# A change to a kernel

A Trainium2 kernel in Tile. Each change is traced through the code before it is run; then its result is given, and at the end why.

## The inputs

From the reference program:

~~~python
kernel_name = 'mk_xattn_seq_d1_seqx_r2_879c67'
_drawn_inputs = setup_inputs
def setup_inputs(seed: int=0):
    np.random.seed(seed)
    _w = jnp.asarray
    def _rec_inputs():
        import jax
        import jax.numpy as jnp
        _rk = jax.random.key(seed)
        x = 7.22e-05 + 1 * jax.random.normal(jax.random.fold_in(_rk, 1), (32, 256, 1024), jnp.float32)
        _lenS = 256 - jax.random.randint(jax.random.fold_in(_rk, 7), (32,), 0, max(1, 256 // 4) + 1, jnp.int32)
        _lenS2 = 256 - jax.random.randint(jax.random.fold_in(_rk, 8), (32,), 0, max(1, 256 // 4) + 1, jnp.int32)
        _ctx_2048P = jax.random.normal(jax.random.fold_in(_rk, 11), (32, 16, 1024), jnp.float32)
        _ctx_2048c = jax.random.dirichlet(jax.random.fold_in(_rk, 511), 0.3 * jnp.ones((16,), jnp.float32), (32, 256))
        _ctx_2048t = jnp.einsum('bsk,bkd->bsd', _ctx_2048c, _ctx_2048P)
        _ctx_2048t = _ctx_2048t * jax.lax.rsqrt(jnp.mean(jnp.square(_ctx_2048t)) + 1e-12) * 0.953939
        ctx_2048 = 4.13588e-05 + 0.999923 * (_ctx_2048t + 0.3 * jax.random.normal(jax.random.fold_in(_rk, 611), (32, 256, 1024), jnp.float32))
        return (x, ctx_2048)
    x, ctx_2048 = _rec_inputs()
    def _L0_xattn_setup():
        import jax, jax.numpy as jnp
        import numpy as np
        B, C, N = (8, 256, 1024)
        key = jax.random.key(seed)
        ks = jax.random.split(key, 7)
        s = 1.0 / np.sqrt(C)
        return {'x': jax.random.normal(ks[0], (B, C, N), dtype=jnp.float32), 'y': jax.random.normal(ks[1], (B, C, N), dtype=jnp.float32), 'w_qk': jax.random.normal(ks[2], (C, C), dtype=jnp.float32) * s, 'w_v': jax.random.normal(ks[3], (C, C), dtype=jnp.float32) * s, 'b_v': jax.random.normal(ks[4], (C,), dtype=jnp.float32) * s, 'w_t': jax.random.normal(ks[5], (C, C), dtype=jnp.float32) * s, 'b_t': jax.random.normal(ks[6], (C,), dtype=jnp.float32) * s}
    _L0_xattn_all = _L0_xattn_setup()
    _L0_xattn_in = {k: v for k, v in _L0_xattn_all.items() if k in ('w_qk', 'w_v', 'b_v', 'w_t', 'b_t')}
    del _L0_xattn_all
    return {'x': x, 'ctx_2048': ctx_2048, 'L0_xattn_w_qk': _L0_xattn_in['w_qk'], 'L0_xattn_w_v': _L0_xattn_in['w_v'], 'L0_xattn_b_v': _L0_xattn_in['b_v'], 'L0_xattn_w_t': _L0_xattn_in['w_t'], 'L0_xattn_b_t': _L0_xattn_in['b_t']}
def setup_inputs(seed=0):
    import zlib
    import numpy as np
    out = dict(_drawn_inputs(seed))
    spreads = {}
    factors = {}
    for name, (base, spread) in spreads.items():
        noise = np.random.default_rng([zlib.crc32(name.encode()), seed]).standard_normal(out[name].shape)
        drawn = base * np.exp(spread * noise) if base else spread * noise
        out[name] = jnp.asarray(drawn.astype(out[name].dtype))
    for name, factor in factors.items():
        out[name] = (out[name] * factor).astype(out[name].dtype)
    return out
~~~

## The kernel

This version passes the check below.

~~~python
from contextlib import ExitStack, nullcontext
import concourse.bass as bass
import concourse.tile as tile
from concourse import mybir
from concourse.bass import ts
from concourse.masks import make_identity
from concourse._compat import with_exitstack
F32 = mybir.dt.float32
F32R = mybir.dt.float32r
AF = mybir.ActivationFunctionType
ALU = mybir.AluOpType
AX = mybir.AxisListType
@with_exitstack
def kernel_body(
    ctx: ExitStack,
    tc: tile.TileContext,
    x: bass.AP,
    y: bass.AP,
    w_qk: bass.AP,
    w_v: bass.AP,
    b_v: bass.AP,
    w_t: bass.AP,
    b_t: bass.AP,
    out: bass.AP,
):
    nc = tc.nc
    B, C, N = x.shape
    P = 128
    KC = C // P
    NT = N // P
    MB = 512
    MH = N // MB
    HT = NT // 2
    EPS = 1e-7
    G32 = 32
    NG = P // G32
    NB = N // G32
    UP = 4096.0
    FORMS = 3
    HIGH, LOW, REST = range(FORMS)
    ORDER = (HIGH, REST, LOW)
    const = ctx.enter_context(tc.tile_pool(name="const", bufs=1))
    ps_m = ctx.enter_context(tc.tile_pool(name="ps_m", bufs=1, space=bass.MemoryType.PSUM))
    one = ctx.enter_context(tc.tile_pool(name="one", bufs=1))
    yp = ctx.enter_context(tc.tile_pool(name="yp", bufs=3))
    ep = ctx.enter_context(tc.tile_pool(name="ep", bufs=3))
    rawp = ctx.enter_context(tc.tile_pool(name="rawp", bufs=4))
    sp = ctx.enter_context(tc.tile_pool(name="sp", bufs=4))
    class InOrder:
        def __init__(self, engine):
            self.engine = engine
            self.last = None
        def __getattr__(self, name):
            def call(*args, **kwargs):
                behind = nullcontext() if self.last is None else tc.issue_after(self.last.ins)
                with behind:
                    self.last = getattr(self.engine, name)(*args, **kwargs)
                return self.last
            return call
    pe, dve, act, pool = (InOrder(g) for g in (nc.tensor, nc.vector, nc.scalar, nc.gpsimd))
    load = nc.sync.dma_start
    banks = ps_m.tile([P, 8, MB], F32, name="banks")
    def pair(j):
        return banks[:, 2 * j : 2 * j + 2]
    def flat(p):
        return p.rearrange("p h m -> p (h m)")
    def value(v):
        return v.bitcast(F32)
    def accumulate(into, from_):
        return pool.dma_start(into, from_, accum_op=ALU.add)
    stage = one.tile([P, KC, N], F32, tag="z", name="stage")
    def two(j):
        return stage.rearrange("p k n -> p (k n)")[:, 2 * j * C : 2 * (j + 1) * C].rearrange(
            "p (k c) -> p k c", k=KC
        )
    wqk, wv, wt = two(0), two(1), two(2)
    ident = two(3)[:, 0, :P]
    bt = two(3)[:, 0, P : P + KC].rearrange("p (k o) -> p k o", o=1)
    bv = two(3)[:, 1]
    for k, start in enumerate((load, act.dma_start)):
        start(wqk[:, k], w_qk[ts(k, P)])
    def raw(name):
        return rawp.tile([P, N], F32, tag="raw", name=name)
    def raw_x(name, b, k, by=load):
        to = raw(f"{name}_{b}_{k}")
        by(to, x[b, ts(k, P)])
        return to
    def y_half(b, half):
        return y[b].rearrange("(k p) n -> p k n", p=P)[:, :, ts(half, MB)]
    x0 = [raw_x("x", 0, k) for k in range(KC)]
    load(wt, w_t.rearrange("(k p) c -> p k c", p=P))
    few = const.tile([P, P], F32, name="few")
    dve.memset(few, 0.0)
    parts = const.tile([P, NB, NG + 1], F32, name="parts")
    dve.memset(parts[:, :, NG], EPS)
    sc = const.tile([P, NB, 1], F32, name="sc")
    ubias = const.tile([P, KC, 1], F32, name="ubias")
    xbias = const.tile([P, KC, 1], F32, name="xbias")
    for _ in range(5):
        pe.matmul(banks[:, 7, :P], few, few, start=True, stop=True)
    make_identity(nc, ident)
    work = one.tile([P, 4, KC * C], F32, tag="xe", name="work")
    def area(j):
        return work[:, j].rearrange("p (k c) -> p k c", k=KC)
    class Weights:
        def __init__(self, name, p, by, d):
            self.forms = const.tile([P, FORMS, KC, C], F32R, name=name)
            self.p, self.by, self.d = p, by, d
            self.h, self.l, self.r = (self.forms[:, j] for j in range(FORMS))
        def high(self, at=slice(0, KC)):
            act.mul(self.h[:, at], self.p[:, at], self.by)
        def minus_high(self):
            dve.scalar_tensor_tensor(self.d, self.p, self.by, value(self.h), ALU.mult, ALU.subtract)
        def low(self):
            act.mul(self.l, self.d, UP)
        def rest(self):
            dve.scalar_tensor_tensor(self.r, self.p, self.by, value(self.l), ALU.mult, ALU.subtract)
    def matmul(into, lhs, rhs, start, stop):
        pe.matmul(into, lhs, rhs, start=start, stop=stop, skip_group_check=True)
    class Queries:
        def __init__(self, q):
            self.b, self.half = divmod(q, MH)
            self.from_ = raw(f"y_{self.b}_{self.half}").rearrange("p (k n) -> p k n", k=KC)
            load(self.from_, y_half(self.b, self.half))
        def high(self):
            self.f = yp.tile([P, FORMS, KC, MB], F32R, tag="yf", name=f"yf_{self.b}_{self.half}")
            act.copy(self.f[:, HIGH], self.from_)
        def minus(self):
            act.mul(self.f[:, REST], value(self.f[:, HIGH]), -1.0)
        def rest(self):
            accumulate(self.f[:, REST], y_half(self.b, self.half))
        def scaled(self):
            act.mul(self.f[:, LOW], value(self.f[:, HIGH]), 1.0 / UP)
        def low(self):
            accumulate(value(self.f[:, LOW]), value(self.f[:, REST]))
    class Right:
        def __init__(self, p, forms):
            self.p = flat(p)
            self.forms = forms
        def high(self):
            act.mul(self.forms[0], self.p, 1.0 / UP)
        def low(self):
            dve.scalar_tensor_tensor(
                self.forms[1], value(self.forms[0]), -UP, self.p, ALU.mult, ALU.add
            )
        def rest(self):
            dve.scalar_tensor_tensor(
                self.forms[2], self.p, 1.0 / UP, value(self.forms[1]), ALU.mult, ALU.subtract
            )
    class Batch:
        def __init__(self, b):
            self.b = b
            self.at = b % 2
            self.row, self.ef, self.uf = {}, {}, []
        def load_x(self):
            self.xr = [raw_x("x", self.b, k) for k in range(KC)]
        def x_high(self, k):
            if k == 0:
                self.xf = one.tile([P, FORMS, KC, N], F32R, tag="xf", name=f"xf_{self.b}")
            act.copy(self.xf[:, HIGH, k], self.xr[k])
        def x_rest(self, k):
            pool.tensor_tensor(
                self.xf[:, REST, k], self.xr[k], value(self.xf[:, HIGH, k]), ALU.subtract
            )
        def x_scaled(self, k):
            act.mul(self.xf[:, LOW, k], value(self.xf[:, HIGH, k]), 1.0 / UP)
        def x_low(self, k):
            accumulate(value(self.xf[:, LOW, k]), value(self.xf[:, REST, k]))
        def channels(self, p, w, i):
            for h in range(MH):
                for j in ORDER:
                    for k in range(KC):
                        matmul(
                            p[:, h],
                            w[:, j, k, ts(i, P)],
                            self.xf[:, j, k, ts(h, MB)],
                            j == ORDER[0] and k == 0,
                            j == ORDER[-1] and k == KC - 1,
                        )
        def keys(self, i):
            if i == 0:
                self.gf = one.tile([P, FORMS, KC, N], F32R, tag="gf", name=f"gf_{self.b}")
            p = pair((self.at + i) % 2)
            self.channels(p, gw.forms, i)
            return Right(p, [self.gf[:, j, i] for j in range(FORMS)])
        def first_keys(self, j, k):
            if not hasattr(self, "gf"):
                self.gf = one.tile([P, FORMS, KC, N], F32R, tag="gf", name=f"gf_{self.b}")
            for i in range(KC):
                for h in range(MH):
                    matmul(
                        pair(i)[:, h],
                        gw.forms[:, j, k, ts(i, P)],
                        self.xf[:, j, k, ts(h, MB)],
                        j == ORDER[0] and k == 0,
                        j == ORDER[-1] and k == KC - 1,
                    )
            return [Right(pair(i), [self.gf[:, f, i] for f in range(FORMS)]) for i in range(KC)]
        def values(self, q):
            p = pair(2 if q else 3 if self.b == 0 else self.at)
            for t in range(HT):
                for j in ORDER:
                    for k in range(KC):
                        matmul(
                            p[:, t // 2, ts(t % 2, C)],
                            self.xf[:, j, k, ts(q * HT + t, P)],
                            vw.forms[:, j, k],
                            t % 2 == 0 and j == ORDER[0] and k == 0,
                            j == ORDER[-1] and k == KC - 1,
                        )
            u = one.tile([P, FORMS, HT * C], F32R, tag=f"uf{q}", name=f"uf_{self.b}_{q}")
            self.uf.append(u)
            return Right(p, [u[:, j] for j in range(FORMS)])
        def straight(self, c, to=3):
            self.channels(pair(to), tw, c)
            self.x_from = pair(to)
        def straight_out(self, c, halves=None):
            if not hasattr(self, "xe"):
                self.xe = one.tile([P, KC, N], F32, tag="xe", name=f"xe_{self.b}")
            at = slice(0, MH) if halves is None else halves
            act.activation(
                self.xe[:, c].rearrange("p (h m) -> p h m", h=MH)[:, at],
                self.x_from[:, at],
                AF.Identity,
                bias=xbias[:, c],
                scale=1.0,
            )
        def place(self, n):
            return pair((self.at + 1 + n) % 2)
        def energy(self, n, halves=range(MH)):
            p = self.place(n)
            yf = ys[self.b * MH + n // HT].f
            for h in halves:
                for j in ORDER:
                    for k in range(KC):
                        matmul(
                            p[:, h],
                            yf[:, j, k, ts(n % HT, P)],
                            self.gf[:, j, k, ts(h, MB)],
                            j == ORDER[0] and k == 0,
                            j == ORDER[-1] and k == KC - 1,
                        )
        def lowest(self, n):
            low = sp.tile([P, 1], F32, tag="nm", name=f"nm_{self.b}_{n}")
            dve.tensor_reduce(low, flat(self.place(n)), AX.X, ALU.min)
            self.row[n] = low
        def exp(self, n):
            rs = sp.tile([P, 1], F32, tag="rs", name=f"rs_{self.b}_{n}")
            p = flat(self.place(n))
            act.activation(p, p, AF.Exp, bias=self.row[n], scale=-1.0, accum_out=rs)
            self.row[n] = rs
        def recip(self, n):
            ri = sp.tile([P, 1], F32, tag="ri", name=f"ri_{self.b}_{n}")
            dve.reciprocal(ri, self.row[n])
            self.row[n] = ri
        def high(self, n, h):
            if n not in self.ef:
                self.ef[n] = ep.tile([P, FORMS, N], F32R, tag="ef", name=f"ef_{self.b}_{n}")
            act.mul(self.ef[n][:, HIGH, ts(h, MB)], self.place(n)[:, h], self.row[n])
        def rest(self, n, h):
            f = self.ef[n][:, :, ts(h, MB)]
            dve.scalar_tensor_tensor(
                f[:, REST], self.place(n)[:, h], self.row[n], value(f[:, HIGH]), ALU.mult, ALU.subtract
            )
        def scaled(self, n):
            act.mul(self.ef[n][:, LOW], value(self.ef[n][:, HIGH]), 1.0 / UP)
        def low(self, n):
            f = self.ef[n]
            pool.tensor_tensor(f[:, LOW], value(f[:, LOW]), value(f[:, REST]), ALU.add)
        def share(self, n, halves=range(MH)):
            p, ri = self.place(n), self.row[n]
            if n == 0:
                self.acc = one.tile([P, N], F32, tag="acc", name=f"acc_{self.b}")
            for h in halves:
                a = self.acc[:, ts(h, MB)]
                if n == 0:
                    dve.tensor_scalar(a, p[:, h], ri, None, ALU.mult)
                else:
                    dve.scalar_tensor_tensor(a, p[:, h], ri, a, ALU.mult, ALU.add)
        def forms(self, n):
            for h in range(MH):
                self.high(n, h)
                self.rest(n, h)
            self.scaled(n)
            self.low(n)
        def attention(self, n, parts=None):
            u = self.uf[n // HT][:, :, ts(n % HT, C)]
            for c, h in parts or [(c, h) for c in range(KC) for h in range(MH)]:
                for j in ORDER:
                    matmul(
                        pair(2 + c)[:, h],
                        u[:, j, ts(c, P)],
                        self.ef[n][:, j, ts(h, MB)],
                        n == 0 and j == ORDER[0],
                        n == NT - 1 and j == ORDER[-1],
                    )
        def columns(self):
            dve.tensor_reduce(
                parts[:, :, 0],
                self.acc.rearrange("p (j r) -> p j r", r=G32),
                AX.X,
                ALU.add,
                apply_transpose=True,
            )
        def inverse(self):
            def moved(out_, in_):
                dve.tensor_reduce(out_, in_.unsqueeze(2), AX.X, ALU.add)
            s = sc[:, :, 0]
            for a in range(1, NG):
                moved(parts[:G32, :, a], parts[ts(a, G32), :, 0])
            dve.tensor_reduce(s[:G32], parts[:G32], AX.X, ALU.add)
            dve.reciprocal(s[:G32], s[:G32])
            moved(s[G32 : 2 * G32], s[:G32])
            moved(s[2 * G32 :], s[: 2 * G32])
            rc = one.tile([P, NB, G32], F32, tag="rc", name=f"rc_{self.b}")
            self.rc = rc.rearrange("p j r -> p (j r)")
            dve.transpose(self.rc, sc.to_broadcast([P, NB, G32]))
        def divided(self, c):
            if c == 0:
                self.z = one.tile([P, KC, N], F32, tag="z", name=f"z_{self.b}")
            dve.scalar_tensor_tensor(
                self.z[:, c], flat(pair(2 + c)), ubias[:, c], self.rc, ALU.add, ALU.mult
            )
        def joined(self, c):
            pool.tensor_tensor(self.z[:, c], self.z[:, c], self.xe[:, c], ALU.add)
        def relu(self, c):
            act.activation(self.z[:, c], self.z[:, c], AF.Relu)
        def load_out(self):
            self.xo = [raw_x("xo", self.b, c) for c in range(KC)]
        def put(self, c):
            pool.tensor_tensor(self.z[:, c], self.z[:, c], self.xo[c], ALU.add)
            load(out[self.b, ts(c, P)], self.z[:, c])
        def end_sum(self, c):
            pool.tensor_tensor(self.xo[c], self.xo[c], self.xe[:, c], ALU.add)
        def end_least(self, c):
            act.mul(self.xe[:, c], self.xe[:, c], -1.0)
        def finish(self, c, h):
            if c == 0 and h == 0:
                self.z = one.tile([P, KC, N], F32, tag="z", name=f"z_{self.b}")
            at = ts(h, MB)
            p, zh, xh = pair(2 + c)[:, h], self.z[:, c, at], self.xo[c][:, at]
            final = (c, h) == (KC - 1, MH - 1)
            dve.scalar_tensor_tensor(p, p, ubias[:, c], self.rc[:, at], ALU.add, ALU.mult)
            dve.tensor_tensor(zh, p, self.xe[:, c, at], ALU.max)
            (dve if final else pool).tensor_tensor(zh, zh, xh, ALU.add)
            load(out[self.b, ts(c, P), at], zh)
    def square(into, left, right):
        for i in range(KC):
            for k in range(KC):
                matmul(
                    into[:, i, :C], left[:, k, ts(i, P)], right[:, k], k == 0, k == KC - 1
                )
    ys = {}
    cur = Batch(0)
    load(wv, w_v.rearrange("(k p) c -> p k c", p=P))
    ys[0] = Queries(0)
    load(bv, b_v.rearrange("(o c) -> o c", o=1).to_broadcast([P, C]))
    ys[1] = Queries(1)
    load(bt, b_t.rearrange("(k p o) -> p k o", p=P, o=1))
    square(pair(2), wqk, wqk)
    cur.xf = one.tile([P, FORMS, KC, N], F32R, tag="xf", name="xf_0")
    cur.xr = x0
    xh, xl, xd = (cur.xf[:, j] for j in (HIGH, LOW, REST))
    def x_rest(k):
        dve.tensor_tensor(xd[:, k], x0[k], value(xh[:, k]), ALU.subtract)
    def x_low(k):
        dve.scalar_tensor_tensor(
            xl[:, k], value(xh[:, k]), 1.0 / UP, value(xd[:, k]), ALU.mult, ALU.add
        )
    gw = Weights("gw", pair(2)[:, :, :C], -UP, area(0))
    dve.tensor_copy(xh[:, 0], x0[0])
    x_rest(0)
    for k in range(KC):
        gw.high(ts(k, 1))
    act.copy(xh[:, 1], x0[1])
    gw.minus_high()
    cur.first_keys(HIGH, 0)
    gw.low()
    x_rest(1)
    gw.rest()
    for i in range(KC):
        for k in range(KC):
            pe.transpose(banks[:, 6, i * C + k * P : i * C + (k + 1) * P], wt[:, k, ts(i, P)], ident)
    wtT = one.tile([P, N], F32, tag="acc", name="wtT")[:, : KC * C]
    act.copy(wtT, banks[:, 6])
    cur.first_keys(HIGH, 1)
    x_low(0)
    square(pair(3), wv, wtT.rearrange("p (k c) -> p k c", k=KC))
    cur.first_keys(REST, 0)
    vw = Weights("vw", pair(3)[:, :, :C], -UP, area(1))
    vw.high()
    cur.first_keys(REST, 1)
    x_low(1)
    vw.minus_high()
    product = area(3)
    dve.tensor_tensor(product, wt, bv.unsqueeze(1).to_broadcast([P, KC, C]), ALU.mult)
    vw.low()
    vw.rest()
    wtb = sp.tile([P, KC], F32, tag="wtb", name="wtb")
    dve.tensor_reduce(wtb, product, AX.X, ALU.add)
    dve.tensor_scalar(ubias[:, :, 0], wtb, EPS, None, ALU.mult)
    dve.tensor_tensor(xbias[:, :, 0], bt[:, :, 0], wtb, ALU.subtract)
    y0 = ys[0]
    y0.high()
    cur.first_keys(LOW, 0)
    k0, k1 = cur.first_keys(LOW, 1)
    pool.tensor_tensor(y0.f[:, REST], y0.from_, value(y0.f[:, HIGH]), ALU.subtract)
    k1.high()
    k1.low()
    k0.high()
    k1.rest()
    k0.low()
    k0.rest()
    y0.scaled()
    pool.tensor_tensor(y0.f[:, LOW], value(y0.f[:, LOW]), value(y0.f[:, REST]), ALU.add)
    tw = const.tile([P, FORMS, KC, C], F32R, name="tw")
    th, tl, td = (tw[:, j].rearrange("p k c -> p (k c)") for j in range(FORMS))
    wd = work[:, 2]
    ys[2] = Queries(2)
    first_order = [(1, 0), (1, 1), (0, 0), (0, 1)]
    last = None
    for b in range(B - 1):
        nxt = Batch(b + 1)
        if b == 0:
            v0 = cur.values(0)
            v0.high()
            v1 = cur.values(1)
            v0.low()
            v0.rest()
            act.copy(th, wtT)
            pool.tensor_tensor(wd, wtT, value(th), ALU.subtract)
            ys[1].high()
            v1.high()
            act.mul(tl, wd, UP)
            pool.tensor_tensor(td, wtT, value(tl), ALU.subtract)
            cur.energy(0)
            cur.lowest(0)
            v1.low()
            ys[1].minus()
            ys[1].rest()
            cur.exp(0)
            cur.energy(1)
            cur.recip(0)
            v1.rest()
            cur.forms(0)
            ys[1].scaled()
            ys[1].low()
            cur.lowest(1)
            cur.share(0)
            cur.straight(0)
            cur.exp(1)
            cur.straight_out(0)
            cur.recip(1)
            cur.straight(1, 2)
            for h in range(MH):
                cur.high(1, h)
                cur.rest(1, h)
            cur.straight_out(1)
            cur.scaled(1)
            cur.low(1)
        else:
            v0 = cur.values(0)
            v0.high()
            cur.energy(0)
            cur.lowest(0)
            v0.low()
            v1 = cur.values(1)
            cur.exp(0)
            cur.recip(0)
            v1.high()
            v0.rest()
            cur.forms(0)
            cur.straight(0)
            cur.straight_out(0)
            last.relu(0)
            last.load_out()
            last.put(0)
            cur.share(0)
            v1.low()
            cur.energy(1)
            cur.lowest(1)
            v1.rest()
            cur.exp(1)
            cur.recip(1)
            cur.straight(1)
            cur.straight_out(1, ts(0, 1))
            for h in range(MH):
                cur.high(1, h)
                cur.rest(1, h)
            cur.straight_out(1, ts(1, 1))
            cur.scaled(1)
            cur.low(1)
        nxt.load_x()
        cur.energy(2)
        cur.share(1)
        for n in range(2, NT):
            if n > 2:
                cur.energy(n)
            cur.lowest(n)
            if n > 2:
                cur.share(n - 1)
            cur.exp(n)
            cur.recip(n)
            cur.forms(n)
            cur.attention(n - 2, first_order if b + n == 2 else None)
            if n == 2:
                nxt.x_high(0)
                nxt.x_rest(0)
            elif n == 3:
                nxt.x_high(1)
                nxt.x_rest(1)
                nxt.x_scaled(0)
            elif n == 4:
                nxt.x_scaled(1)
                nxt.x_low(0)
                nxt.x_low(1)
            if last and n == 5:
                last.relu(1)
                last.put(1)
            elif n == 5:
                ys[2].high()
                ys[2].minus()
                ys[2].rest()
            elif n == 6 and not last:
                ys[2].scaled()
                ys[2].low()
        k0 = nxt.keys(0)
        cur.share(NT - 1)
        k0.high()
        k0.low()
        k0.rest()
        cur.columns()
        cur.inverse()
        cur.attention(NT - 2)
        later = [q for q in (2 * b + 3, 2 * b + 4) if q < B * MH]
        k1 = nxt.keys(1)
        for q in later:
            ys[q] = Queries(q)
            ys[q].high()
            ys[q].minus()
            if q == later[0]:
                k1.high()
            ys[q].rest()
            ys[q].scaled()
        k1.low()
        k1.rest()
        cur.attention(NT - 1)
        for c in range(KC):
            cur.divided(c)
            cur.joined(c)
        for q in later:
            ys[q].low()
        last, cur = cur, nxt
    units = [(n, c, h) for n in range(NT - 2) for c in range(KC) for h in range(MH)]
    def attend(count):
        for _ in range(count):
            n, c, h = units.pop(0)
            cur.attention(n, [(c, h)])
    v0 = cur.values(0)
    v0.high()
    cur.energy(0)
    cur.lowest(0)
    v0.low()
    v1 = cur.values(1)
    cur.exp(0)
    cur.recip(0)
    v1.high()
    v0.rest()
    cur.forms(0)
    cur.straight(0)
    cur.straight_out(0)
    last.relu(0)
    last.load_out()
    last.put(0)
    cur.share(0)
    v1.low()
    cur.energy(1)
    cur.lowest(1)
    v1.rest()
    cur.straight(1)
    cur.energy(2)
    cur.exp(1)
    cur.straight_out(1, ts(0, 1))
    cur.recip(1)
    more_ef = one.tile([P, KC, FORMS, N], F32R, tag="xf", name="more_ef")
    for n in (3, 4):
        cur.ef[n] = more_ef[:, n - 3]
    for n in range(1, NT):
        if n > 1:
            cur.exp(n)
            cur.recip(n)
        cur.high(n, 0)
        cur.share(n, [1])
        cur.rest(n, 0)
        if n == 1:
            cur.straight_out(1, ts(1, 1))
        if n + 1 < NT:
            cur.lowest(n + 1)
        cur.high(n, 1)
        cur.share(n, [0])
        cur.rest(n, 1)
        if n + 2 < NT:
            cur.energy(n + 2)
            attend(3)
        cur.scaled(n)
        cur.low(n)
        if n == 2:
            last.relu(1)
            last.put(1)
            cur.load_out()
        elif n == 4:
            cur.end_sum(0)
        elif n == 5:
            cur.end_sum(1)
    attend(len(units))
    cur.columns()
    cur.inverse()
    for c in range(KC):
        cur.end_least(c)
    for c in range(KC):
        for h in range(MH):
            for n in (NT - 2, NT - 1):
                cur.attention(n, [(c, h)])
            cur.finish(c, h)
_INS = [
    "x", "ctx_2048", "L0_xattn_w_qk", "L0_xattn_w_v", "L0_xattn_b_v", "L0_xattn_w_t", "L0_xattn_b_t",
]
_OUTS = [((32, 256, 1024), "float32")]
def kernel(**inputs):
    import numpy as _np
    import concourse.bacc as _bacc
    import concourse.tile as _tile
    from concourse import mybir as _mybir
    from concourse.bass_utils import run_bass_kernel_spmd as _run
    nc = _bacc.Bacc("TRN2", target_bir_lowering=False, num_devices=1)
    arrays, args = {}, []
    for name in _INS:
        a = _np.ascontiguousarray(inputs[name])
        arrays[f"in_{name}_dram"] = a
        args.append(nc.dram_tensor(f"in_{name}_dram", a.shape, _mybir.dt.from_np(a.dtype), kind="ExternalInput").ap())
    for i, (shape, dtype) in enumerate(_OUTS):
        dt = _mybir.dt.from_np(_np.dtype(dtype))
        args.append(nc.dram_tensor(f"out_{i}_dram", shape, dt, kind="ExternalOutput").ap())
    with _tile.TileContext(nc) as tc:
        kernel_body(tc, *args)
    r = _run(nc, [arrays], core_ids=[0])
    got = tuple(r.results[0][f"out_{i}_dram"] for i in range(len(_OUTS)))
    return got[0]
~~~

## The check

Each version is built for the chip and then run in the instruction-level simulator with its race detector on. The run must end, and the outputs must be finite and agree with the reference within bounds. A version can fail by a data race, a semaphore race, a deadlock, NaN or inf, wrong values, a read of memory that it has not written, or a refusal by the build. The simulator fills memory that was never written with NaN and refuses most reads of bytes that still belong to an earlier tile. Tile gives a tile its slot at its first write; tiles of one tag take their slots in the order in which the code first writes them, while other ready work may be reordered; a deadlock over slots is found when the kernel is built. The race detector takes semaphore waits and drains, with what follows from them, as order. Queue order serves between TensorE's matmuls and transposes, except in the row-tile case below; on another engine it does not order a compute instruction's write after an earlier compute instruction's read, whatever the distance. It also counts as data races, when nothing orders them, two engines on one PSUM bank and 32-partition quadrant, reads included; two matmuls from different row tiles of one tiling mode into one bank and quadrant; and two Pool instructions in which different Q7 cores both read or both write the same 16 partitions, the cores being counted from each operand's start partition. A wait on an engine's compute instruction covers its earlier compute instructions. Most reads of SBUF or PSUM bytes last written under another tensor's name are refused, padding included.

## Change 1, to the kernel above

~~~diff
--- before.py
+++ after.py
@@ -91,6 +91,8 @@
     load(wt, w_t.rearrange("(k p) c -> p k c", p=P))
     few = const.tile([P, P], F32, name="few")
     dve.memset(few, 0.0)
+    eps = const.tile([P, NB], F32, name="eps")
+    dve.memset(eps, EPS / NG)
     parts = const.tile([P, NB, NG + 1], F32, name="parts")
     dve.memset(parts[:, :, NG], EPS)
     sc = const.tile([P, NB, 1], F32, name="sc")
@@ -264,8 +266,8 @@
             )
         def scaled(self, n):
             act.mul(self.ef[n][:, LOW], value(self.ef[n][:, HIGH]), 1.0 / UP)
-        def low(self, n):
-            f = self.ef[n]
+        def low(self, n, at=slice(0, None)):
+            f = self.ef[n][:, :, at]
             pool.tensor_tensor(f[:, LOW], value(f[:, LOW]), value(f[:, REST]), ALU.add)
         def share(self, n, halves=range(MH)):
             p, ri = self.place(n), self.row[n]
@@ -312,9 +314,19 @@
             dve.reciprocal(s[:G32], s[:G32])
             moved(s[G32 : 2 * G32], s[:G32])
             moved(s[2 * G32 :], s[: 2 * G32])
+            self.turned()
+        def turned(self):
             rc = one.tile([P, NB, G32], F32, tag="rc", name=f"rc_{self.b}")
             self.rc = rc.rearrange("p j r -> p (j r)")
             dve.transpose(self.rc, sc.to_broadcast([P, NB, G32]))
+        def group_sums(self, into, of, start):
+            pe.matmul(into, few, of, start=start, stop=not start, skip_group_check=True)
+        def end_inverse(self):
+            into = self.place(NT - 2)[:, 0, :NB]
+            self.group_sums(into, eps, True)
+            self.group_sums(into, parts[:, :, 0], False)
+            dve.reciprocal(sc[:, :, 0], into)
+            self.turned()
         def divided(self, c):
             if c == 0:
                 self.z = one.tile([P, KC, N], F32, tag="z", name=f"z_{self.b}")
@@ -330,20 +342,43 @@
         def put(self, c):
             pool.tensor_tensor(self.z[:, c], self.z[:, c], self.xo[c], ALU.add)
             load(out[self.b, ts(c, P)], self.z[:, c])
-        def end_sum(self, c):
-            pool.tensor_tensor(self.xo[c], self.xo[c], self.xe[:, c], ALU.add)
-        def end_least(self, c):
-            act.mul(self.xe[:, c], self.xe[:, c], -1.0)
-        def finish(self, c, h):
-            if c == 0 and h == 0:
-                self.z = one.tile([P, KC, N], F32, tag="z", name=f"z_{self.b}")
+        def end_sum(self, c, at=slice(0, None)):
+            xo = self.xo[c][:, at]
+            pool.tensor_tensor(xo, xo, self.xe[:, c, at], ALU.add)
+        def end_least(self, c, at=slice(0, None)):
+            act.mul(self.xe[:, c, at], self.xe[:, c, at], -1.0)
+        def piece(self, c, h):
             at = ts(h, MB)
-            p, zh, xh = pair(2 + c)[:, h], self.z[:, c, at], self.xo[c][:, at]
-            final = (c, h) == (KC - 1, MH - 1)
-            dve.scalar_tensor_tensor(p, p, ubias[:, c], self.rc[:, at], ALU.add, ALU.mult)
-            dve.tensor_tensor(zh, p, self.xe[:, c, at], ALU.max)
-            (dve if final else pool).tensor_tensor(zh, zh, xh, ALU.add)
-            load(out[self.b, ts(c, P), at], zh)
+            return pair(2 + c)[:, h], self.z[:, c, at], self.xe[:, c, at], self.xo[c][:, at]
+        def divide(self, c, h, to):
+            dve.scalar_tensor_tensor(
+                to, pair(2 + c)[:, h], ubias[:, c], self.rc[:, ts(h, MB)], ALU.add, ALU.mult
+            )
+        def finish(self, c, h, last=False):
+            p, zh, least, xh = self.piece(c, h)
+            self.divide(c, h, p)
+            to = p if last else zh
+            dve.tensor_tensor(to, p, least, ALU.max)
+            (dve if last else pool).tensor_tensor(zh, to, xh, ALU.add)
+            load(out[self.b, ts(c, P), ts(h, MB)], zh)
+        def open_first(self, c, h):
+            self.z = one.tile([P, KC, N], F32, tag="z", name=f"z_{self.b}")
+            p, zh, xe, xh = self.piece(c, h)
+            self.divide(c, h, zh)
+            pool.tensor_tensor(zh, zh, xe, ALU.add)
+            act.activation(zh, zh, AF.Relu)
+        def close_first(self, c, h):
+            p, zh, xe, xh = self.piece(c, h)
+            pool.tensor_tensor(zh, zh, xh, ALU.add)
+            load(out[self.b, ts(c, P), ts(h, MB)], zh)
+    def gather_groups():
+        two_groups = 2 * G32
+        pool.tensor_tensor(
+            few[:, :two_groups], ident[:, :two_groups], ident[:, two_groups:], ALU.add
+        )
+        pool.tensor_tensor(few[:, :G32], few[:, :G32], few[:, G32:two_groups], ALU.add)
+        for a in range(1, NG):
+            pool.tensor_copy(few[:, ts(a, G32)], few[:, :G32])
     def square(into, left, right):
         for i in range(KC):
             for k in range(KC):
@@ -503,6 +538,8 @@
             cur.recip(n)
             cur.forms(n)
             cur.attention(n - 2, first_order if b + n == 2 else None)
+            if b == 0 and n == 4:
+                gather_groups()
             if n == 2:
                 nxt.x_high(0)
                 nxt.x_rest(0)
@@ -585,6 +622,7 @@
     more_ef = one.tile([P, KC, FORMS, N], F32R, tag="xf", name="more_ef")
     for n in (3, 4):
         cur.ef[n] = more_ef[:, n - 3]
+    AHEAD, BEHIND = (2, 2, 0, 0, 0), (2, 2, 3, 3, 3)
     for n in range(1, NT):
         if n > 1:
             cur.exp(n)
@@ -598,10 +636,13 @@
             cur.lowest(n + 1)
         cur.high(n, 1)
         cur.share(n, [0])
+        if n == NT - 1:
+            break
         cur.rest(n, 1)
         if n + 2 < NT:
+            attend(AHEAD[n - 1])
             cur.energy(n + 2)
-            attend(3)
+            attend(BEHIND[n - 1])
         cur.scaled(n)
         cur.low(n)
         if n == 2:
@@ -609,19 +650,35 @@
             last.put(1)
             cur.load_out()
         elif n == 4:
-            cur.end_sum(0)
+            cur.end_sum(0, ts(1, MB))
         elif n == 5:
             cur.end_sum(1)
+    n = NT - 1
+    half = rawp.tile([P, MB], F32, tag="raw", name="half")
+    act.mul(half, cur.place(n)[:, 1], cur.row[n])
+    cur.scaled(n)
+    cur.end_least(0, ts(1, MB))
+    cur.end_least(1)
+    cur.low(n, ts(0, MB))
+    f = cur.ef[n][:, :, ts(1, MB)]
+    pool.tensor_tensor(f[:, REST], half, value(f[:, HIGH]), ALU.subtract)
+    cur.low(n, ts(1, MB))
     attend(len(units))
     cur.columns()
-    cur.inverse()
+    def end_attention(c, h):
+        for n in (NT - 2, NT - 1):
+            cur.attention(n, [(c, h)])
+    cur.end_inverse()
     for c in range(KC):
-        cur.end_least(c)
+        cur.attention(NT - 2, [(c, 0)])
+    cur.attention(NT - 1, [(0, 0)])
+    cur.open_first(0, 0)
+    cur.attention(NT - 1, [(1, 0)])
+    cur.finish(1, 0)
+    cur.close_first(0, 0)
     for c in range(KC):
-        for h in range(MH):
-            for n in (NT - 2, NT - 1):
-                cur.attention(n, [(c, h)])
-            cur.finish(c, h)
+        end_attention(c, 1)
+        cur.finish(c, 1, c == KC - 1)
 _INS = [
     "x", "ctx_2048", "L0_xattn_w_qk", "L0_xattn_w_v", "L0_xattn_b_v", "L0_xattn_w_t", "L0_xattn_b_t",
 ]
~~~

### Trace

1. Hunks in order.
 - `eps` [128,32] F32 in `const`, set by DVE to `EPS / NG`.
 - `low(n, at)` slices the free axis of `ef[n]`.
 - `inverse` now ends in `turned()`. New are `group_sums` (PE, `few` stationary) and `end_inverse` (PSUM `place(6)[:,0,:32]`, `sc`).
 - `end_sum` and `end_least` take a column range. `finish` is rewritten, and `divide`, `open_first` and `close_first` are new, on `z`, `xe`, `xo` and pairs 2 and 3.
 - `gather_groups` overwrites `few` from `ident` on Pool, called at `b == 0 and n == 4`.
 - The tail gets the `AHEAD`/`BEHIND` counts, a `break` at n=7, a tile `half` (tag `raw`), split `low`, and reordered attention and finish.

2. Space. In bytes per partition:
 - `const`: 512+640+128+8+8+3*6144 = 19728, now plus 128.
 - `one`: z 8192, xe 8192, xf 24576, gf 24576, uf0 and uf1 24576, acc 4096, rc 4096, in all 98304.
 - `yp` 36864, `ep` 36864, `rawp` 16384, `sp` four tags of four small tiles, about 512 if each takes 32 bytes.
 - The sum is about 208784 against about 208 KiB (the Trainium skill's SBUF page: 224 KiB active less 16 KiB scratch). `half` is 2048 bytes in an existing 4096-byte slot. It fits with about 4 KB over.

3. Is `ident` alive when `gather_groups` reads it? `ident` lies in `stage`, tag `z`, bufs=1. The next tile of that tag is `z_0`, first written in `divided(0)` after the n loop of b=0, so the read precedes it in the code. `bt` begins at column P=128, so the `bt` load does not touch columns 0..127. `z_0` now also waits for these Pool reads, which need only `ident` and the finished warm-up matmuls on `few`. No cycle arises.

4. Contents of `few`. Columns 0..63 become ident[p,m]+ident[p,m+64], which is 1 where p%64==m. Then columns 0..31 add columns 32..63, giving 1 where p%32==m. The copies for a=1,2,3 fill the rest, and a=1 overwrites columns 32..63 after they were read. Thus few[p,q]=1 exactly when p%32==q%32. Every operand starts at partition 0 with 128 partitions, so each Q7 core stays in its own 16, and out equal to in0 elementwise is harmless. Tile makes the waits against the warm-up reads.

5. `end_inverse` values. For q, the first matmul gives 4 * EPS/4 = EPS. The second adds the four `parts[32a+q%32, j, 0]`. The old code summed the same four plus `parts[..., NG]` = EPS on 32 partitions and then spread the result to the other groups; here all 128 partitions receive it directly. `turned()` transposes the same `sc`. Shapes agree: stationary [128,128], moving [128,32] (step 5 for `parts`, each element 4-byte aligned), output [128,32]. All are F32, with no F32R operand needing a rounding producer.

6. Bank of `end_inverse`. B is 32, so the last batch has `at`=1. `place(6)` is pair((1+1+6)%2)=pair(0), bank 0. Does anything still need it? The n=6 readers (exp, high, rest, share, lowest) all come earlier in the code, and n=7 lives in pair(1). The first matmul has start=True, which clears the bits of bank 0 and overwrites; the second has start=False and adds on set bits, as the Trainium skill's PSUM page describes. Attention groups are in banks 4..7, so no other open group is cleared. The DVE reciprocal takes one PSUM input and waits by Tile's tracking.

7. `columns()` needs a complete `acc`. At n=7 the loop runs high(7,0), share [1], rest(7,0), high(7,1), share [0], then breaks. Both halves are shared before the break. Only `rest(7,1)`, `scaled` and `low` are cut, and all three reappear below it.

8. The replacement for `rest(7,1)`: `half` = p*ri by ScalarE from PSUM, then Pool computes `half - HIGH` into REST, with no PSUM operand on Pool. That is the same quantity as p*ri-HIGH. `scaled(7)` writes all of LOW from both HIGH halves; low(7) half 0 uses REST half 0 from `rest(7,0)`, and half 1 follows the Pool subtraction. All bytes of `ef[7]` are written before `attention(7)`.

9. Slots of tag `raw` (4): near the end come the two xr_31 tiles, y_31_1, two xo_30, two xo_31, then `half`. `half` needs one of the older tiles released; `last.put(1)` at n=2 is the last reader of xo_30 and depends only on earlier work. No wait on later work follows.

10. Attend counts. There are 24 units. n=1: 2, energy(3), 2 covers attention(0). n=2: 4 covers attention(1), with `ef[1]` finished at the end of n=1. n=3: three units of 2. n=4: one of 2 and two of 3. n=5: two of 3 and one of 4, `ef[4]` having been finished at n=4. That is 17, and 7 remain for `attend(len(units))`. Slots of `ep`: ef[5] reuses ef[0], ef[6] ef[1] and ef[7] ef[2], whose last attention is queued at n=1, 2 and 4, all ahead of the need.

11. Does moving two units ahead of energy(3) touch pair(3) too soon? Those units are (0,0) and (0,1), in pair(2), which `v0` finished reading earlier. Units (1,0) and (1,1) come after `straight_out(1, ts(1,1))` in the code, so Tile orders them behind that read.

12. Final pieces. Half (0,0): `xo[0]` is summed only in columns 512..1023 and `xe[:,0]` negated only there, so `open_first`/`close_first` compute relu(p+xe)+x with untouched data. The others use max(p,-xe)+(x+xe), equal to it. `end_sum` reads at n=4 and 5 precede the `end_least` negations. The `z` tile is made in `open_first` before `finish(1,0)` and its piece.

13. Each of n=6,7 meets (0,0), (1,0), (0,1), (1,1) once; stop falls on n=7's last form. In `finish(1,1,True)` the max writes F32 back to PSUM, then DVE adds p and `xh`: one PSUM input per instruction, 4-byte writes. The in-place PSUM ops come after that bank's last matmul.

14. Forecast: no fault was found. The riskiest new access is the `few` rewrite from `ident` in the reused `z` slot, closed by the call at `b == 0 and n == 4`, before `divided(0)` takes the slot. The next is bank 0 in `end_inverse`, closed by `place(NT - 2)` being idle after n=6. The version should pass.

Verdict before the run: it passes the check (chance of passing: 88 in 100).

### Result

The version passed the check.

## Why change 1 passed

A near version deadlocked:

~~~text
DeadlockException: Deadlock detected!
Tile z_0_667 (needed by I-668, InstTensorScalarPtr from kernel.py::57) is waiting for a slot of tag 'z' of pool 'one' (bufs=1); all of that tag's slots are held by stage_77.
Tile y_2_1_1122 (needed by I-1123, InstDMACopy from kernel.py::126) is waiting for a slot of tag 'raw' of pool 'rawp' (bufs=4); all of that tag's slots are held by x_2_0_818, x_2_1_820, xo_0_0_768, xo_0_1_770.
If the tiles on a line above must be live at the same time, raise bufs= for their tag or give some of them another tag.
  line 696, in kernel: with _tile.TileContext(nc) as tc:
~~~

From that version to this one (the hunks that bear on the fault; 5 others are left out):

~~~diff
--- before.py
+++ after.py
@@ -536,5 +539,5 @@
             cur.forms(n)
             cur.attention(n - 2, first_order if b + n == 2 else None)
-            if b == 1 and n == 4:
+            if b == 0 and n == 4:
                 gather_groups()
             if n == 2:
~~~

The riskiest place is the late read of `ident`. It is a view of `stage`, which holds the only slot of tag `z` in pool `one` (bufs=1), and `z_0` takes that slot at its first write, in `divided(0)` at the end of b=0. Tile's rule, that a tile's slot is released only after all its accessors, decides the case. Here `if b == 0 and n == 4:` puts `gather_groups()` inside the n loop of b=0, before `cur.divided(c)`, so `stage` can be released first.

The near version had `if b == 1 and n == 4:`. Then `stage` stayed live until b=1, while `z_0` was needed at the end of b=0. The printed hunk does not show on which engine the near version's `gather_groups` ran. Issued through the `InOrder` wrapper of DVE, Pool or ACT, it stays behind `divided`, `joined` or `last.relu(0)`, each of which needs `z_0`, so the cycle closed. The message names this: `z_0_667` waits for tag `z`, "held by stage_77". Its second line is likely downstream: `xo_0_0_768` and `xo_0_1_770` wait for `last.put`, which needs `z_0`, and so `y_2_1_1122` finds no `raw` slot.

A change of engine alone is likely no cure: on Pool, for example, `joined` touches `z_0` ahead of a b=1 call. No printed run settles that. The build found this cycle, so no program reached a chip.

The trace in hindsight. Step 3 decided it: it placed the `ident` reads before `z_0`'s first write. Its "need only" is too narrow, since the `InOrder` wrapper also keeps these Pool reads behind earlier Pool work such as `low(4)`; none of that work needs `z_0`, so its conclusion stands. Step 11 has a false detail: "in pair(2), which `v0` finished reading earlier". In `values`, q=0 of batch 31 uses `pair(self.at)`, pair(1); pair(2) belongs to q=1, so its reader is `v1`. The conclusion stands, because `v1.rest()` precedes the attend calls in the code. The conclusion's other counts recompute: 17 units plus 7 make 24, `place(6)` is pair(0), and the space sum is 208784 bytes of about 208 KiB. The pass settles step 9's release of a `raw` slot for `half` and step 2's guess of small `sp` tiles, as far as the build fitting them goes.

To carry over. When a change adds a later read of a tile whose tag has bufs=1, check that the read comes in the code before the first write of that tag's next tile, since the slot is released only after every accessor.
